# A change to a kernel

A Trainium2 kernel in raw Bass. Each change is traced through the code before it is run; then its result is given, and at the end why.

## The inputs

From the reference program:

~~~python
kernel_name = 'mk_decoder_preln_d1_seqx_r2_1687d3'
~~~

The reference program's inputs, by name, type and shape:

~~~text
x: float32 [16, 100, 512]
ctx_768: float32 [16, 722, 384]
L0_attn_Wq: float32 [512, 512]
L0_attn_bq: float32 [512]
L0_attn_Wk: float32 [512, 512]
L0_attn_bk: float32 [512]
L0_attn_Wv: float32 [512, 512]
L0_attn_bv: float32 [512]
L0_attn_Wo: float32 [512, 512]
L0_attn_bo: float32 [512]
L0_xattn_q_w: float32 [512, 512]
L0_xattn_q_b: float32 [512]
L0_xattn_kv_w: float32 [384, 1024]
L0_xattn_kv_b: float32 [1024]
L0_xattn_proj_w: float32 [512, 512]
L0_xattn_proj_b: float32 [512]
L0_ffn_gate_w: float32 [8, 512]
L0_ffn_gate_b: float32 [8]
L0_ffn_expert_w: float32 [8, 512, 512]
L0_ffn_expert_b: float32 [8, 512]
~~~

## The kernel

This version passes the check below. Parts that the changes do not touch are left out, as marked.

~~~python
from contextlib import ExitStack
import concourse.bass as bass
import numpy as np
from concourse import mybir
F32 = mybir.dt.float32
F16 = mybir.dt.float16
ALU = mybir.AluOpType
ACT = mybir.ActivationFunctionType
AXIS = mybir.AxisListType
P = 128
B, L, D = 16, 100, 512
LC, DC = 722, 384
H, DH = 16, 32
E = 8
T = B * L
KD, KC = D // P, DC // P
HT = P // DH
CT = 6
CW = 121
LCP = CT * CW
HC = LC // 2
HP = LCP // 2
TT = (T + P - 1) // P
TLAST = T - (TT - 1) * P
WSCALE = 32.0
PSCALE = 1.0 / (WSCALE * WSCALE)
SOFT = PSCALE / float(np.sqrt(DH))
EPS = 1e-5
MASKED = -1e30
BANK = 512
# ... lines 31 to 45 left out
    ["X2T", "CV1", "CQ"],
    ["CV2", "CV3"],
    ["CV4"],
    ["CV5"],
# ... lines 50 to 64 stand in the diff
        return len(names), sum(c in SPLIT for c in names)
    def _before(self, which):
        every = [c for step in STEP_CHUNKS for c in step]
# ... lines 68 to 75 stand in the diff
        head = every - 2
        if isinstance(self.n, int):
            start = self._before(0)
        else:
            start = 2 * head + (0 if self.odd else every)
        return (start + self.order.index(chunk)) % 2
    def done(self, chunk):
        return self._before(0) + self.order.index(chunk) + 1
    def high_done(self, chunk):
        return self._before(1) + sum(c in SPLIT for c in self.order[:self.order.index(chunk) + 1])
    def all_before(self):
        return self._before(0)
def build_layer(nc, x, ctx, sWq, sbq, sWk, sbk, sWv, sbv, sWo, sbo, cWq, cbq, cWkv, cbkv, cWp, cbp,
                gW, gb, eW, eb, rope, x2_dram, out):
    with ExitStack() as stack:
        def sb(name, shape, dt=F32):
            return stack.enter_context(nc.sbuf_tensor(name, shape, dt))
        def sem(name):
            return stack.enter_context(nc.semaphore(name))
# ... lines 95 to 98 left out
        ident = sb("ident", [P, P])
# ... lines 100 to 105 left out
        half = sb("half", [P, 1])
# ... lines 107 to 119 left out
        c_raw = sb("c_raw", [CW, CT, DC])
        c_flat = c_raw[:].rearrange("p t c -> p (t c)")
        s_sc = c_flat[0:L, 0:H * L].rearrange("q (g c) -> q g c", g=4)
        s_scT = s_sc.bitcast(F16)
        s_max, s_sum, s_rinv = sb("s_max", [L, H]), sb("s_sum", [L, H]), sb("s_rinv", [L, H])
# ... lines 125 to 131 stand in the diff
        c_rinv = sb("c_rinv", [L, H])
        c_out = sb("c_out", [L, D])
        arena = sb("arena", [P, 2, H, LC], F16)
        stack_k = [arena[0:3 * DH, i] for i in range(2)]
        flat32 = arena[:].rearrange("p a h c -> p (a h c)").bitcast(F32)
        psum = stack.enter_context(nc.psum_tensor("psum", [P, 8, BANK], F32))
# ... lines 138 to 140 left out
        const_loaded, setup_done, ident_done = sem("const_loaded"), sem("setup_done"), sem("ident_done")
        bias_ready_T, bias_done = sem("bias_ready_T"), sem("bias_done")
        raw_loaded = [sem(f"raw_loaded{i}") for i in range(5)]
        raw2_loaded = sem("raw2_loaded")
        wT_ready, wT_high, wT_low = sem("wT_ready"), sem("wT_high"), sem("wT_low")
        w_high, w_low = sem("w_high"), sem("w_low")
        x_loaded, ctx_loaded = sem("x_loaded"), sem("ctx_loaded")
        chunk_ready, chunk_high, chunk_out = sem("chunk_ready"), sem("chunk_high"), sem("chunk_out")
        bn_done, stats_done, ln_shift, ln_rstd, norm_done = (
            sem(n) for n in ("bn_done", "stats_done", "ln_shift", "ln_rstd", "norm_done"))
        x_biased = sem("x_biased")
        qk_rotated, qk_high, qk_split = (sem(n) for n in ("qk_rotated", "qk_high", "qk_split"))
        cq_high, cq_split = sem("cq_high"), sem("cq_split")
        s_max_done, s_shifted, s_exp, s_sum_done, s_rinv_done, s_out_done = (
            sem(n) for n in ("s_max_done", "s_shifted", "s_exp", "s_sum_done", "s_rinv_done", "s_out_done"))
        cq_stacked = [sem(f"cq_stacked{c}") for c in range(HT)]
        k_stacked = [sem(f"k_stacked{c}") for c in range(HT)]
        score_ready, max_done, bias_ready, exp_done = (
            sem(n) for n in ("score_ready", "max_done", "bias_ready", "exp_done"))
        pT_ready, pT_high, pT_low, pT_out, head_done = (
            sem(n) for n in ("pT_ready", "pT_high", "pT_low", "pT_out", "head_done"))
        c_rinv_done, c_summed, c_out_done = sem("c_rinv_done"), sem("c_summed"), sem("c_out_done")
        bv_high, bv_split, bv_ready, bv_folded = (sem(n) for n in ("bv_high", "bv_split", "bv_ready", "bv_folded"))
        x2_stored = sem("x2_stored")
        wait_over = sem("wait_over")
        def wait_alone(engine, semaphore, value):
            engine.wait_ge(semaphore, value)
            if not isinstance(value, int):
                engine.sem_inc(wait_over, 1)
        def split3(pe, out_ap, pairs):
            last = None
            for i, (a, b) in enumerate(pairs):
                for j, (pa, pb) in enumerate(((0, 0), (0, 1), (1, 0))):
# ... lines 174 to 183 stand in the diff
        wT_e = [w_cross["q"], w_cross["p"]]
# ... lines 185 to 191 stand in the diff
        best = sb("best", [P, TT])
        g_now = sb("g_now", [P, 2, TT])
        gT_tok = c_flat[0:E, 0:TT * P].rearrange("e (t p) -> e t p", t=TT)
        e_bias = c_flat[0:E, TT * P:TT * P + D]
        y_zeroed, g_loaded = sem("y_zeroed"), sem("g_loaded")
# ... lines 197 to 212 stand in the diff
                body(2 * i + 1, 1, i, True)
                body(2 * i + 2, 0, i + 1, True)
            for e in range(E - 3, E):
# ... lines 216 to 236 stand in the diff
                n = min(P, T - t * P)
                sp.wait_ge(y_done, TT * (E - 1) + t + 1)
# ... lines 239 to 245 stand in the diff
                pe.wait_ge(e_low, c - 1)
            for o in range(KD):
# ... lines 248 to 352 stand in the diff
            def step(op):
                op.then_inc(route, 1)
                done[0] += 1
# ... lines 356 to 369 stand in the diff
            step(dve.tensor_tensor(gates, gates, over(best), ALU.mult))
            dve.wait_ge(rank_set, E)
            for i in range(2):
                src = gates if i == 0 else tie
                step(dve.tensor_reduce(best[:], src, AXIS.X, ALU.max))
# ... lines 375 to 377 left out
                if i == 0:
                    step(dve.tensor_tensor(picked, first, over(best), ALU.is_equal))
                    step(dve.scalar_tensor_tensor(tie, picked, -4.0, gates, ALU.mult, ALU.add))
                else:
                    step(dve.tensor_tensor(first, first, over(best), ALU.is_equal))
                    step(dve.tensor_tensor(picked, picked, first, ALU.add))
            step(dve.tensor_tensor(gates, gates, picked, ALU.mult))
# ... lines 385 to 411 stand in the diff
            body(Iteration(0, False, tail=False))
            with engine.Fori(0, (peel_from - 1) // 2) as i:
                body(Iteration(2 * i + 1, True))
                body(Iteration(2 * i + 2, False))
            for n in range(peel_from, B):
# ... lines 417 to 421 left out
        def load_ctx(sp, m):
            full = CT - 1
            sp.dma_start(c_raw[:, 0:full], ctx[m, 0:full * CW].rearrange("(t p) c -> p t c", p=CW))\
              .then_inc(ctx_loaded, 16)
            sp.dma_start(c_raw[0:LC - full * CW, full], ctx[m, full * CW:LC]).then_inc(ctx_loaded, 16)
        def sync_iteration(sp, it):
            n, m = it.n, it.n + 1
# ... lines 429 to 434 stand in the diff
            if it.prep:
                odd_m = not it.odd
                if not (isinstance(n, int) and n == B - 2):
                    wait_alone(sp, chunk_out, it.done("OP"))
# ... lines 439 to 441 left out
                wait_alone(sp, chunk_out, it.done(f"CK{2 * KD - 1}"))
                for c in range(HT):
                    for r, part in enumerate((0, 0, 1)):
                        sp.dma_start(stack_k[odd_m][DH * r:DH * (r + 1), c::HT],
                                     split_k[DH * c:DH * (c + 1), part]).then_inc(k_stacked[c], 16)
                wait_alone(sp, cq_split, m + 1)
                for c in range(HT):
# ... lines 449 to 454 stand in the diff
            for i, b in enumerate((sbq, sbk, cbq, cbkv[0:D], sbv, cbkv[D:2 * D])):
                sp.dma_start(b_rows[KD * i:KD * (i + 1)], b.rearrange("(m p) -> m p", p=P)).then_inc(const_loaded, 16)
            for dst, b in ((b_so, sbo), (b_cp, cbp)):
                sp.dma_start(dst[:], b.partition_broadcast(L)).then_inc(const_loaded, 16)
            sp.dma_start(g_bias[:], gb.partition_broadcast(P)).then_inc(const_loaded, 16)
# ... lines 460 to 476 left out
        def pe_chunk(pe, it, name):
# ... lines 478 to 480 left out
            done = it.done(name)
            if not (isinstance(done, int) and done <= 2):
                pe.wait_ge(chunk_out, done - 2)
            last = None
            kind, i = name[:2], int(name[2:]) if name[2:].isdigit() else 0
            if name in ("X1T", "X2T"):
                pe.wait_ge(norm_done, 2 * m + (1 if name == "X1T" else 2))
                for k in range(KD):
                    last = pe.transpose(f[:, k * L:(k + 1) * L], x_norm[:, k * P:(k + 1) * P], ident[0:L, 0:L])
            elif name in ("SQ", "SK", "CQ"):
                pe.wait_ge(chunk_out, it.done("X2T" if name == "CQ" else "X1T"))
                w = w_cross["q"] if name == "CQ" else w_self[name[1].lower()]
                for o in range(KD):
                    last = split3(pe, f[:, o * L:(o + 1) * L],
                                  [(lambda p, k=k: w[:, k, p, o * P:(o + 1) * P], lambda p, k=k: xT[:, p, k])
                                   for k in range(KD)])
            elif name == "SV":
                last = split3(pe, f[0:L, 0:D], [(lambda p, k=k: xT[:, p, k], lambda p, k=k: w_self["v"][:, k, p])
                                                for k in range(KD)])
            elif kind == "SS":
                pe.wait_ge(qk_split, 2 * m + 2)
                rows = slice(DH * i, DH * (i + 1))
                for o in range(KD):
                    for c, (a, b) in enumerate(((QHIGH, KHIGH), (QHIGH, KLOW), (QLOW, KHIGH))):
                        last = pe.matmul(f[0:L, o * L:(o + 1) * L], split_qk[rows, a, o], split_qk[rows, b, o],
                                         start=c == 0, stop=c == 2)
            elif kind == "SP":
                pe.wait_ge(s_exp, 2 * m + i // 2 + 1)
                for j in range(4):
                    last = pe.transpose(f[0:L, j * L:(j + 1) * L], s_sc[:, i, j * L:(j + 1) * L], ident[0:L, 0:L])
            elif kind == "SO":
                pe.wait_ge(chunk_out, it.done("SP3"))
                for j in range(H // 2):
                    h = H // 2 * i + j
                    for p in range(2):
                        c = (p * 4 + h // 4) * L
                        last = pe.matmul(f[0:L, j * 2 * DH:(j + 1) * 2 * DH], s_scT[:, h % 4, c:c + L],
                                         sv[:, h].rearrange("k p d -> k (p d)"), start=p == 0, stop=p == 1)
            elif name in ("OT", "TT"):
# ... lines 520 to 524 left out
                for k in range(KD):
                    last = pe.transpose(f[:, k * L:(k + 1) * L], src[:, k * P:(k + 1) * P], ident[0:L, 0:L])
            elif name in ("OP", "TP"):
                pe.wait_ge(chunk_out, it.done("OT" if name == "OP" else "TT"))
                w = w_self["o"] if name == "OP" else w_cross["p"]
                last = split3(pe, f[0:L, 0:D], [(lambda p, k=k: oT[:, p, k], lambda p, k=k: w[:, k, p])
                                                for k in range(KD)])
            elif kind == "CX":
                pe.wait_ge(ctx_loaded, 16 * 2 * (m + 1))
                k, hf = i // 2, i % 2
                for j in range(3):
                    last = pe.transpose(f[:, j * CW:(j + 1) * CW], c_raw[:, 3 * hf + j, k * P:(k + 1) * P],
                                        ident[0:CW, 0:CW])
            elif kind == "CK":
                pe.wait_ge(chunk_out, it.done("CX5"))
                o, hf = i // 2, i % 2
# ... lines 541 to 546 stand in the diff
                              [(lambda p, k=k: cT[:, k, p, i * CW:(i + 1) * CW],
                                lambda p, k=k: w_kv[:, k, p, D:2 * D]) for k in range(KC)])
            last.then_inc(chunk_ready, 1)
        def pe_scores(pe, n, odd, h):
# ... lines 551 to 553 left out
            if h < HT:
                pe.wait_ge(k_stacked[h], 16 * 3 * (n + 1))
                pe.wait_ge(cq_stacked[h], 16 * 3 * (n + 1))
            for hf in range(2):
                last = pe.matmul(score[h % 2][0:L, hf, 0:HC], stack_q[odd][:, h],
                                 stack_k[odd][:, h, hf * HC:(hf + 1) * HC], start=True, stop=True)
            last.then_inc(score_ready, 1)
        def pe_head_out(pe, n, odd, h):
            pe.wait_ge(pT_out, H * n + h + 1)
            o = OCOL + 2 * DH * (h % 2)
            for t in range(CT):
                for p in range(2):
                    last = pe.matmul(pT[0:L, h % 4 // 2, o:o + 2 * DH], probT[:, p, t * L:(t + 1) * L],
                                     cv[odd][:, t, h].rearrange("k p d -> k (p d)"),
                                     start=t + p == 0, stop=t + p == CT)
            last.then_inc(head_done, 1)
        def pe_transpose_probs(pe, n, h):
# ... lines 571 to 574 left out
            for t in range(CT):
                last = pe.transpose(pT[0:CW, t // 3, (t % 3) * L:(t % 3 + 1) * L],
                                    prob[h % 2][:, t * CW:(t + 1) * CW], ident[0:L, 0:L])
            last.then_inc(pT_ready, 1)
# ... lines 579 to 600 left out
        def _(pe):
            pe.wait_ge(ident_done, 2)
            pe.wait_ge(const_loaded, 16 * 10)
            pe.transpose(psum[:, 7, 0:6 * KD], b_rows[:], ident[0:6 * KD, 0:6 * KD]).then_inc(bias_ready_T, 1)
            raw = flat32[:, 0:5 * KD * D].rearrange("p (w k f) -> p w k f", w=5, k=KD)
            for i in range(4 * KD):
# ... lines 607 to 612 left out
                for o in range(KD):
                    last = pe.transpose(psum[:, i % 8, o * P:(o + 1) * P], raw[:, w, o, k * P:(k + 1) * P], ident[:])
                last.then_inc(wT_ready, 1)
# ... lines 616 to 626 left out
        def act_chunk(act, it, name):
# ... lines 628 to 630 left out
            act.wait_ge(chunk_ready, it.done(name))
            kind, i = name[:2], int(name[2:]) if name[2:].isdigit() else 0
# ... lines 633 to 641 left out
            elif kind == "CX":
                op = act.activation(cT[:, i // 2, 0, (i % 2) * HP:(i % 2 + 1) * HP], f[:, 0:HP], ACT.Copy)
            elif kind == "CK":
                if i == 0 and not (isinstance(it.n, int) and it.n < 0):
                    for c in range(HT):
# ... lines 647 to 652 stand in the diff
        def act_exp(act, n, odd, h):
            act.wait_ge(bias_ready, H * n + h + 1)
            act.activation(prob[h % 2][:, 0:LC].rearrange("q (a k) -> q a k", a=2), score[h % 2][0:L, :, 0:HC],
                           ACT.Exp, bias=c_bias[:, int(odd), h:h + 1], scale=SOFT,
# ... lines 657 to 682 left out
        def _(act):
# ... lines 684 to 689 left out
            act.activation(w_cross["q"][:, :, 0], raw[:, 4], ACT.Copy, scale=WSCALE).then_inc(w_high, 1)
            act.wait_ge(raw2_loaded, 16 * 2)
            act.activation(w_cross["p"][:, :, 0], raw[:, 0], ACT.Copy, scale=WSCALE).then_inc(w_high, 1)
            kv = flat32[:, KD * D:KD * D + KC * 2 * D].rearrange("p (k f) -> p k f", k=KC)
            act.activation(w_kv[:, :, 0], kv, ACT.Copy, scale=WSCALE).then_inc(w_high, 1)
# ... lines 695 to 697 left out
        def dve_chunk(dve, it, name):
# ... lines 699 to 701 left out
            kind, i = name[:2], int(name[2:]) if name[2:].isdigit() else 0
            if name in SPLIT:
                dve.wait_ge(chunk_high, it.high_done(name))
            else:
                dve.wait_ge(chunk_ready, it.done(name))
            def low(dst, src, high):
                return dve.tensor_tensor(dst, src, high, ALU.subtract)
# ... lines 709 to 733 left out
            elif name == "OP":
                dve.wait_ge(x_biased, 2 * m + 1)
                if not (isinstance(n, int) and n < 1):
                    dve.wait_ge(x2_stored, 16 * n)
                op = dve.scalar_tensor_tensor(x_mid[odd_m][:], f[0:L, 0:D], PSCALE, x_in[:], ALU.mult, ALU.add)
            elif name == "TP":
                buf = x_mid[not it.odd]
                dve.wait_ge(x_biased, 2 * n)
                op = dve.scalar_tensor_tensor(buf[:], f[0:L, 0:D], PSCALE, buf[:], ALU.mult, ALU.add)
            elif kind == "CX":
                c = slice((i % 2) * HP, (i % 2 + 1) * HP)
                op = low(cT[:, i // 2, 1, c], f[:, 0:HP], cT[:, i // 2, 0, c])
            elif kind == "CK":
# ... lines 747 to 752 stand in the diff
        def dve_max(dve, n, odd, h):
            g = H * n + h
            dve.wait_ge(score_ready, g + 1)
            if not (isinstance(g, int) and g < 2 * H):
# ... lines 757 to 771 left out
        def dve_heads_sum(dve, n, group):
            dve.wait_ge(head_done, H * n + 4 * group + 4)
            parts = pT[0:L, :, OCOL:OCOL + 4 * DH].rearrange("q a (b p d) -> q a b p d", p=2, d=DH)
            return dve.tensor_reduce(
                c_out[:, 4 * DH * group:4 * DH * (group + 1)].rearrange("q (a b d) -> q a b d", a=2, b=2),
                parts.rearrange("q a b p d -> q a b d p"), AXIS.X, ALU.add)
        def dve_stats(dve, src, count):
            if not (isinstance(count, int) and count < 1):
                dve.wait_ge(ln_shift, 2 * count)
# ... lines 781 to 790 stand in the diff
                    dve.tensor_reduce(s_sum[:, 8 * i:8 * i + 8],
                                      s_sc[:, 2 * i:2 * i + 2].rearrange("q g (j k) -> q (g j) k", j=4),
                                      AXIS.X, ALU.add).then_inc(s_sum_done, 1)
                    if i == 1:
                        dve.wait_ge(s_sum_done, 2 * m + 2)
                        dve.reciprocal(s_rinv[:].rearrange("q (o g) -> q g o", g=HT),
                                       s_sum[:].rearrange("q (g o) -> q g o", g=HT)).then_inc(s_rinv_done, 1)
# ... lines 798 to 823 left out
        def dve_prep(dve, it, name):
            dve_chunk(dve, it, name)
            if name[:2] == "SS":
                i = int(name[2])
                dve.wait_ge(chunk_out, it.done(name))
                dve.tensor_reduce(s_max[:, 4 * i:4 * i + 4], s_sc[:, i].rearrange("q (j k) -> q j k", j=4),
                                  AXIS.X, ALU.max).then_inc(s_max_done, 1)
            if name == "OP":
                dve.wait_ge(chunk_out, it.done("OP"))
                dve_stats(dve, x_mid[not it.odd][:], 2 * (it.n + 1) + 1)
        @block.vector
        def _(dve):
            raw = flat32[:, 0:5 * KD * D].rearrange("p (w k f) -> p w k f", w=5, k=KD)
            dve.memset(ident[:], 0.0).then_inc(ident_done, 1)
            dve.memset(mask[:], 0.0).then_inc(setup_done, 1)
            dve.memset(c_raw[96:CW, CT - 1], 0.0).then_inc(setup_done, 1)
            for i in range(2):
                last = dve.memset(prob[i][:, LC:LCP], 0.0)
            last.then_inc(setup_done, 1)
            dve.memset(half[:], -0.5).then_inc(setup_done, 1)
            for e in range(E):
                dve.memset(rank[:, e:e + 1], float(E - e)).then_inc(rank_set, 1)
# ... lines 846 to 854 left out
            for i in range(4 * KD):
                dve.wait_ge(wT_high, i + 1)
                w = w_self["qkvo"[i // KD]]
                dve.scalar_tensor_tensor(w[:, i % KD, 1], psum[:, i % 8], WSCALE, w[:, i % KD, 0],
                                         ALU.mult, ALU.subtract).then_inc(wT_low, 1)
# ... lines 860 to 871 left out
        def pool_norm(pool, src, count, x_bias):
            wait_alone(pool, stats_done, count + 1)
            pool.tensor_scalar(shift[0:L, 0:1], moments[0:L, 0:1], -1.0, None, ALU.mult).then_inc(ln_shift, 1)
            pool.tensor_scalar(shift[0:L, 1:2], moments[0:L, 1:2], EPS, None, ALU.add).then_inc(ln_shift, 1)
            pool.wait_ge(ln_shift, 2 * count + 2)
            pool.tensor_tensor(rstd[0:L], shift[0:L, 1:2], half[0:L], ALU.pow).then_inc(ln_rstd, 1)
# ... lines 878 to 881 left out
            pool.tensor_tensor(src, src, x_bias[:], ALU.add).then_inc(x_biased, 1)
# ... lines 883 to 886 left out
        def pool_iteration(pool, it):
            n, m = it.n, it.n + 1
            begun = not (isinstance(n, int) and n <= 0)
            if it.prep:
                for i, name in enumerate(("SQ", "SK")):
                    tmp = (tmp_q, tmp_k)[i]
                    pool.wait_ge(chunk_out, it.done(name))
# ... lines 894 to 901 left out
                    else:
                        pool.tensor_copy(split_qk[:, KHIGH], tmp_k[:]).then_inc(qk_high, 1)
                        pool.wait_ge(qk_high, m + 1)
                        pool.tensor_tensor(split_qk[:, KLOW], tmp_k[:], split_qk[:, KHIGH], ALU.subtract)\
                            .then_inc(qk_split, 1)
            if begun:
                pool.wait_ge(c_rinv_done, n)
                pool.wait_ge(pT_out, H * n + 1) if it.cross else pool.wait_ge(c_summed, 1)
# ... lines 910 to 915 stand in the diff
                    scores = s_sc[:, g].rearrange("q (j k) -> q j k", j=4)
                    pool.tensor_tensor(scores, scores, s_max[:, 4 * g:4 * g + 4].unsqueeze(2).to_broadcast([L, 4, L]),
                                       ALU.subtract).then_inc(s_shifted, 1)
                for i in range(2):
                    pool.wait_ge(s_rinv_done, m + 1)
                    pool.wait_ge(chunk_out, it.done(f"SO{i}"))
                    heads = s_out[:, i * D // 2:(i + 1) * D // 2].rearrange("q (h d) -> q h d", h=H // 2)
                    pool.tensor_tensor(heads, heads, s_rinv[:, i * H // 2:(i + 1) * H // 2].unsqueeze(2)
                                       .to_broadcast([L, H // 2, DH]), ALU.mult).then_inc(s_out_done, 1)
                pool_norm(pool, x_mid[not it.odd][:], 2 * m + 1, b_cp)
                wait_alone(pool, chunk_out, it.done("CQ"))
# ... lines 927 to 930 left out
        def _(pool):
            pool.wait_ge(ident_done, 1)
            pool.affine_select(out=ident[:], in_=ident[:], compare_op=ALU.not_equal, fill=1.0, base=0,
                               pattern=[[-1, P]], channel_multiplier=1).then_inc(ident_done, 1)
            pool.wait_ge(setup_done, 4)
            pool.affine_select(out=mask[:], in_=mask[:], compare_op=ALU.is_ge, fill=MASKED, base=0,
                               pattern=[[-1, L]], channel_multiplier=1).then_inc(setup_done, 1)
# ... lines 938 to 944 stand in the diff
        "L0_ffn_expert_b"]
def rotation_table():
    i = np.arange(DH // 2, dtype=np.float32)
    theta = np.arange(L, dtype=np.float32)[None, :] * np.power(np.float32(10000.0), -2.0 * i / DH,
# ... lines 949 to 966 left out
~~~

## The check

Each version is built for the chip and then run in the instruction-level simulator with its race detector on. The run must end, and the outputs must be finite and agree with the reference within bounds. A version can fail by a data race, a semaphore race, a deadlock, NaN or inf, wrong values, a read of memory that it has not written, or a refusal by the build. The simulator fills memory that was never written with NaN and refuses most reads of bytes that still belong to an earlier tile.

## Change 1, to the kernel above

~~~diff
--- before.py
+++ after.py
@@ -50,15 +50,23 @@
 ]
 EXP_STEPS = (5, 6)
 SUM_STEPS = (6, 7)
+EARLY = 11
+FFN_CHUNKS = {
+    B - 1: {0: ["FG0", "FW0"], 1: ["FW1"], 2: ["FW2"], 3: ["FW3"], **{t + 3: [f"FX{t}"] for t in range(EARLY)}},
+    B: {0: ["FL0"], 15: [f"FX{t}" for t in range(EARLY, TT)] + ["FL1"]},
+}
 PE_ORDER = "S0OT123"
 ACT_ORDER = "0PE123"
 DVE_ORDER = "M0L123"
 SPLIT = ("X1T", "SV", "SP0", "SP1", "SP2", "SP3", "OT", "X2T", "TT") + tuple(
-    [f"CX{c}" for c in range(6)] + [f"CK{c}" for c in range(8)] + [f"CV{c}" for c in range(6)])
+    [f"CX{c}" for c in range(6)] + ["FG0"] + [f"FW{k}" for k in range(KD)] + [f"FX{t}" for t in range(TT)] + [f"CK{c}" for c in range(8)] + [f"CV{c}" for c in range(6)])
 class Iteration:
     def __init__(self, n, odd, cross=True, prep=True, tail=True):
         self.n, self.odd, self.cross, self.prep, self.tail = n, odd, cross, prep, tail
         self.steps = [[c for c in step if (tail if c in ("TT", "TP") else prep)] for step in STEP_CHUNKS]
+        if isinstance(n, int):
+            for step, chunks in FFN_CHUNKS.get(n, {}).items():
+                self.steps[step] = self.steps[step] + chunks
         self.order = [c for step in self.steps for c in step]
     @staticmethod
     def _count(names):
@@ -68,8 +76,9 @@
         head = self._count([c for c in every if c not in ("TT", "TP")])[which]
         each = self._count(every)[which]
         if isinstance(self.n, int):
+            last = ["TT", "TP"] + [c for step in FFN_CHUNKS[B - 1].values() for c in step]
             return 0 if self.n < 0 else head if self.n == 0 else (
-                2 * head + (min(self.n, B - 1) - 1) * each + (self.n - B + 1 > 0) * self._count(["TT", "TP"])[which])
+                2 * head + (min(self.n, B - 1) - 1) * each + (self.n - B + 1 > 0) * self._count(last)[which])
         return 2 * head + (self.n - 1) * each
     def bank(self, chunk):
         every = sum(len(s) for s in STEP_CHUNKS)
@@ -125,7 +134,8 @@
         oT = xT
         cT = sb("cT", [P, KC, 2, LCP], F16)
         split_k = sb("split_k", [P, 2, KD, LC], F16)
-        cv = [sb(f"cv{i}", [CW, CT, H, 2, DH], F16) for i in range(2)]
+        cv_all = [sb(f"cv{i}", [P, CT * H * 2 * DH], F16) for i in range(2)]
+        cv = [c[0:CW].rearrange("k (t h p d) -> k t h p d", t=CT, h=H, p=2) for c in cv_all]
         prob = [sb(f"prob{i}", [L, LCP]) for i in range(2)]
         probT = sb("probT", [CW, 2, CT * L], F16)
         c_max, c_bias, c_sum = (sb(n, [L, 2, H]) for n in ("c_max", "c_bias", "c_sum"))
@@ -174,10 +184,13 @@
                     last = pe.matmul(out_ap, a(pa), b(pb), start=(i == 0 and j == 0),
                                      stop=(i == len(pairs) - 1 and j == 2))
             return last
-        xT3 = arena[:].rearrange("p a h c -> p (a h c)")[:, 0:2 * KD * TT * P]\
-            .rearrange("p (s k t) -> p s k t", s=2, k=KD)
-        raw_e = [flat32[:, KD * TT * P + i * KD * D:KD * TT * P + (i + 1) * KD * D]
-                 .rearrange("p (o h) -> p o h", o=KD) for i in range(2)]
+        arena16 = arena[:].rearrange("p a h c -> p (a h c)")
+        xT3 = [(arena16[:, t * 2 * D:(t + 1) * 2 * D] if t < EARLY
+                else cv_all[0][:, 2 * KD * D + (t - EARLY) * 2 * D:2 * KD * D + (t - EARLY + 1) * 2 * D])
+               .rearrange("p (s k t) -> p s k t", s=2, k=KD) for t in range(TT)]
+        k_flat = split_k[:].rearrange("p s k c -> p (s k c)").bitcast(F32)
+        raw_e = [r.rearrange("p (o h) -> p o h", o=KD)
+                 for r in (k_flat[:, 5 * TT * E:5 * TT * E + KD * D], cv_all[0].bitcast(F32)[:, 0:KD * D])]
         self32 = w_self_all[:].rearrange("p w k s f -> p (w k s f)").bitcast(F32)
         y = self32[:, 0:TT * D].rearrange("p (t d) -> p t d", t=TT)
         y_norm = [self32[:, (TT + i) * D:(TT + i + 1) * D] for i in range(2)]
@@ -185,7 +198,6 @@
         stats3, moments3 = sb("stats3", [P, 2, 6]), sb("moments3", [P, TT, 2])
         rstd3, nmean3 = sb("rstd3", [P, TT]), sb("nmean3", [P, TT])
         g_raw, g_T, g_bias = x_in[0:E], sb("g_T", [P, 2, KD, E], F16), sb("g_bias", [P, E])
-        k_flat = split_k[:].rearrange("p s k c -> p (s k c)").bitcast(F32)
         gates, picked, first, tie, g_scaled = (
             k_flat[:, i * TT * E:(i + 1) * TT * E].rearrange("p (t e) -> p t e", e=E) for i in range(5))
         rank = sb("rank", [P, E])
@@ -197,16 +209,14 @@
         y_loaded = [sem(f"y_loaded{t}") for t in range(TT)]
         e_loaded = [sem(f"e_loaded{i}") for i in range(2)]
         f_bn, f_stats, f_half, f_rstd, f_norm = (sem(n) for n in ("f_bn", "f_stats", "f_half", "f_rstd", "f_norm"))
-        f_T, f_high, f_low = sem("f_T"), sem("f_high"), sem("f_low")
-        gT_ready, gT_high, gT_low = sem("gT_ready"), sem("gT_high"), sem("gT_low")
-        logits_ready, route, g_exp = sem("logits_ready"), sem("route"), sem("g_exp")
+        route, g_exp = sem("route"), sem("g_exp")
         tokT_ready, tokT_out, eb_ready, eb_out = (sem(n) for n in ("tokT_ready", "tokT_out", "eb_ready", "eb_out"))
         e_T, e_high, e_low = sem("e_T"), sem("e_high"), sem("e_low")
         g_now_set, y_ready, y_done, y_stored = (sem(n) for n in ("g_now_set", "y_ready", "y_done", "y_stored"))
         rank_set = sem("rank_set")
         last_it = Iteration(B, False, cross=False, prep=False)
-        ALL_CHUNKS = last_it.all_before() + 2
-        ROUTED = 21
+        ALL_CHUNKS = last_it.all_before() + len(last_it.order)
+        ROUTED = 20
         def experts(engine, body):
             body(0, 0, 0, True)
             with engine.Fori(0, (E - 4) // 2) as i:
@@ -216,21 +226,19 @@
                 body(e, e % 2, e // 2, e < E - 1)
         def load_expert(sp, e, odd):
             sp.dma_start(raw_e[odd], eW[e].rearrange("(o p) h -> p o h", p=P)).then_inc(e_loaded[odd], 16)
+        def load_y(sp, t):
+            n = min(P, T - t * P)
+            sp.wait_ge(x2_stored, 16 * ((t * P + n - 1) // L + 1))
+            if t == TT - 1:
+                sp.wait_ge(y_zeroed, 1)
+            sp.dma_start(y[0:n, t], x2_dram.rearrange("b l d -> (b l) d")[t * P:t * P + n]).then_inc(y_loaded[t], 16)
         def ffn_sync(sp):
             sp.wait_ge(chunk_out, ALL_CHUNKS)
-            sp.wait_ge(x2_stored, 16 * B)
-            sp.wait_ge(y_zeroed, 1)
-            sp.dma_start(g_raw, gW).then_inc(g_loaded, 16)
-            sp.dma_start(e_bias, eb).then_inc(g_loaded, 16)
-            for t in range(TT):
-                n = min(P, T - t * P)
-                sp.dma_start(y[0:n, t], x2_dram.rearrange("b l d -> (b l) d")[t * P:t * P + n]).then_inc(y_loaded[t], 16)
-                if t == 3:
-                    load_expert(sp, 0, 0)
-            load_expert(sp, 1, 1)
             def next_raw(e, odd, pair, more):
-                if not isinstance(e, int) or e < E - 2:
-                    wait_alone(sp, e_low, KD * (e + 1))
+                if isinstance(e, int) and e == 0:
+                    load_expert(sp, 2, 0)
+                elif not isinstance(e, int) or e < E - 2:
+                    wait_alone(sp, e_low, KD * e)
                     load_expert(sp, e + 2, odd)
             experts(sp, next_raw)
             for t in range(TT):
@@ -239,7 +247,7 @@
                 sp.dma_start(out.rearrange("b l d -> (b l) d")[t * P:t * P + n], y[0:n, t]).then_inc(y_stored, 16)
             sp.wait_ge(y_stored, 16 * TT)
         def pe_expert_T(pe, e, odd, pair, k):
-            c = KD * e + k
+            c = KD * (e - 1) + k
             if k == 0:
                 pe.wait_ge(e_loaded[odd], 16 * (pair + 1))
             if not (isinstance(c, int) and c < 2):
@@ -248,105 +256,69 @@
                 last = pe.transpose(psum[:, 4 + k % 2, o * P:(o + 1) * P], raw_e[odd][:, o, k * P:(k + 1) * P], ident[:])
             last.then_inc(e_T, 1)
         def ffn_tensor(pe):
-            pe.wait_ge(chunk_out, ALL_CHUNKS)
-            pe.wait_ge(g_loaded, 32)
-            for k in range(KD):
-                last = pe.transpose(psum[:, 7, k * E:(k + 1) * E], g_raw[:, k * P:(k + 1) * P], ident[0:E, 0:E])
-            last.then_inc(gT_ready, 1)
-            pe.wait_ge(gT_low, 1)
-            for t in range(TT):
-                pe.wait_ge(f_norm, t + 1)
-                if t >= 4:
-                    pe.wait_ge(f_low, t - 3)
-                for k in range(KD):
-                    last = pe.transpose(psum[:, t % 4, k * P:(k + 1) * P], y_norm[t % 2][:, k * P:(k + 1) * P], ident[:])
-                last.then_inc(f_T, 1)
-                if t >= 1:
-                    pe_logits(pe, t - 1)
-            pe_logits(pe, TT - 1).then_inc(logits_ready, 1)
-            for k in range(KD):
-                pe_expert_T(pe, 0, 0, 0, k)
-            pe.wait_ge(route, ROUTED)
-            for t in range(TT):
-                if t >= 4 and t % 4 == 0:
-                    pe.wait_ge(tokT_out, t // 4)
-                last = pe.transpose(psum[0:E, 6, (t % 4) * P:(t % 4 + 1) * P], gates[:, t], ident[:])
-                if t % 4 == 3 or t == TT - 1:
-                    last.then_inc(tokT_ready, 1)
-            for t in range(TT):
-                pe.wait_ge(tokT_out, t // 4 + 1)
+            def tile(e, odd, t):
+                c = TT * e + t
+                if not (isinstance(e, int) and c < 4):
+                    pe.wait_ge(y_done, c - 1 if t < 2 and not odd else c - 3)
+                split3(pe, psum[:, (t + odd) % 4, 0:D],
+                       [(lambda p, k=k: xT3[t][:, p, k], lambda p, k=k: wT_e[odd][:, k, p])
+                        for k in range(KD)]).then_inc(y_ready, 1)
+            def bias(t):
                 if t >= 2:
                     pe.wait_ge(eb_out, t - 1)
-                pe.matmul(psum[:, 2 + t % 2, 0:D], gT_tok[:, t], e_bias, start=True, stop=True).then_inc(eb_ready, 1)
+                pe.matmul(psum[:, 6 + t % 2, 0:D], gT_tok[:, t], e_bias, start=True, stop=True).then_inc(eb_ready, 1)
+            def expert_0():
+                for t in range(4):
+                    tile(0, 0, t)
+                    if t == 1:
+                        pe_expert_T(pe, 1, 1, 0, 0)
+                pe.wait_ge(route, ROUTED)
+                for t in range(TT):
+                    if t % 4 == 0 and t >= 8:
+                        pe.wait_ge(tokT_out, t // 4 - 1)
+                    last = pe.transpose(psum[0:E, 6 + t // 4 % 2, (t % 4) * P:(t % 4 + 1) * P], gates[:, t], ident[:])
+                    if t % 4 == 3 or t == TT - 1:
+                        last.then_inc(tokT_ready, 1)
+                for t in range(4, TT):
+                    tile(0, 0, t)
+                    if t % 3 == 1:
+                        pe_expert_T(pe, 1, 1, 0, t // 3)
+                    if t == 5:
+                        pe.wait_ge(tokT_out, (TT + 3) // 4)
+                    for b in bias_tiles(t):
+                        bias(b)
             def expert(e, odd, pair, more):
+                if isinstance(e, int) and e == 0:
+                    return expert_0()
                 for t in range(TT):
-                    c = TT * e + t
                     if t == 0:
-                        pe.wait_ge(e_low, KD * (e + 1))
-                    if not (isinstance(e, int) and c < 2):
-                        pe.wait_ge(y_done, c - 1)
-                    split3(pe, psum[:, (t + odd) % 4, 0:D],
-                           [(lambda p, k=k: xT3[:, p, k, t * P:(t + 1) * P], lambda p, k=k: wT_e[odd][:, k, p])
-                            for k in range(KD)]).then_inc(y_ready, 1)
+                        pe.wait_ge(e_low, KD * e)
+                    tile(e, odd, t)
                     if more and t % 3 == 1 and t // 3 < KD:
                         pe_expert_T(pe, e + 1, 1 - odd, pair + odd, t // 3)
-            pe.wait_ge(eb_out, TT)
+            pe.wait_ge(chunk_out, ALL_CHUNKS)
             experts(pe, expert)
-        def pe_logits(pe, t):
-            pe.wait_ge(f_low, t + 1)
-            return split3(pe, psum[:, 7, 64 + t * E:64 + (t + 1) * E],
-                          [(lambda p, k=k: xT3[:, p, k, t * P:(t + 1) * P], lambda p, k=k: g_T[:, p, k])
-                           for k in range(KD)])
+        def bias_tiles(t):
+            return range(2 * (t - 6), min(2 * (t - 5), TT)) if t >= 6 else ()
         def ffn_scalar(act):
-            act.wait_ge(gT_ready, 1)
-            act.activation(g_T[:, 0].rearrange("p k e -> p (k e)"), psum[:, 7, 0:KD * E], ACT.Copy, scale=WSCALE)\
-               .then_inc(gT_high, 1)
-            for t in range(TT):
-                act.wait_ge(f_T, t + 1)
-                act.activation(xT3[:, 0, :, t * P:(t + 1) * P], psum[:, t % 4].rearrange("p (k t) -> p k t", k=KD),
-                               ACT.Copy).then_inc(f_high, 1)
             def expert_high(e, odd, k):
-                act.wait_ge(e_T, KD * e + k + 1)
+                act.wait_ge(e_T, KD * (e - 1) + k + 1)
                 act.activation(wT_e[odd][:, k, 0], psum[:, 4 + k % 2], ACT.Copy, scale=WSCALE).then_inc(e_high, 1)
-            for k in range(KD):
-                expert_high(0, 0, k)
-            act.wait_ge(route, 3)
-            act.activation(gates, gates, ACT.Exp).then_inc(g_exp, 1)
-            for i in range((TT + 3) // 4):
-                act.wait_ge(tokT_ready, i + 1)
-                n = min(4, TT - 4 * i)
-                act.activation(gT_tok[:, 4 * i:4 * i + n].rearrange("e t p -> e (t p)"), psum[0:E, 6, 0:n * P],
-                               ACT.Copy).then_inc(tokT_out, 1)
-            experts(act, lambda e, odd, pair, more: [expert_high(e + 1, 1 - odd, k) for k in range(KD)] if more else None)
+            def expert(e, odd, pair, more):
+                for k in range(KD if more else 0):
+                    expert_high(e + 1, 1 - odd, k)
+                    if isinstance(e, int) and e == 0 and k == 0:
+                        act.wait_ge(route, 2)
+                        act.activation(gates, gates, ACT.Exp).then_inc(g_exp, 1)
+                        for i in range((TT + 3) // 4):
+                            act.wait_ge(tokT_ready, i + 1)
+                            n = min(4, TT - 4 * i)
+                            act.activation(gT_tok[:, 4 * i:4 * i + n].rearrange("e t p -> e (t p)"),
+                                           psum[0:E, 6 + i % 2, 0:n * P], ACT.Copy).then_inc(tokT_out, 1)
+            experts(act, expert)
         def ffn_vector(dve):
-            dve.wait_ge(chunk_out, ALL_CHUNKS)
-            dve.memset(y[TLAST:P, TT - 1], 0.0).then_inc(y_zeroed, 1)
-            dve.wait_ge(gT_high, 1)
-            dve.scalar_tensor_tensor(g_T[:, 1].rearrange("p k e -> p (k e)"), psum[:, 7, 0:KD * E], WSCALE,
-                                     g_T[:, 0].rearrange("p k e -> p (k e)"), ALU.mult, ALU.subtract)\
-               .then_inc(gT_low, 1)
-            for t in range(TT):
-                dve.wait_ge(y_loaded[t], 16)
-                if t >= 2:
-                    dve.wait_ge(f_stats, t - 1)
-                dve.bn_stats(stats3[:, t % 2], y[:, t]).then_inc(f_bn, 1)
-                dve.wait_ge(f_bn, t + 1)
-                dve.bn_aggr(moments3[:, t], stats3[:, t % 2]).then_inc(f_stats, 1)
-            def low(t):
-                dve.wait_ge(f_high, t + 1)
-                dve.tensor_tensor(xT3[:, 1, :, t * P:(t + 1) * P], psum[:, t % 4].rearrange("p (k t) -> p k t", k=KD),
-                                  xT3[:, 0, :, t * P:(t + 1) * P], ALU.subtract).then_inc(f_low, 1)
-            dve.wait_ge(f_rstd, 1)
-            for t in range(TT):
-                if t >= 2:
-                    dve.wait_ge(f_T, t - 1)
-                dve.tensor_scalar(y_norm[t % 2], y[:, t], nmean3[:, t:t + 1], rstd3[:, t:t + 1], ALU.add, ALU.mult)\
-                   .then_inc(f_norm, 1)
-                if t >= 1:
-                    low(t - 1)
-            low(TT - 1)
             def expert_low(e, odd, k):
-                dve.wait_ge(e_high, KD * e + k + 1)
+                dve.wait_ge(e_high, KD * (e - 1) + k + 1)
                 dve.scalar_tensor_tensor(wT_e[odd][:, k, 1], psum[:, 4 + k % 2], WSCALE, wT_e[odd][:, k, 0],
                                          ALU.mult, ALU.subtract).then_inc(e_low, 1)
             done = [0]
@@ -356,14 +328,9 @@
                 dve.wait_ge(route, done[0])
             def over(a):
                 return a[:].unsqueeze(2).to_broadcast([P, TT, E])
-            dve.wait_ge(logits_ready, 1)
-            step(dve.scalar_tensor_tensor(gates, psum[:, 7, 64:64 + TT * E].rearrange("p (t e) -> p t e", e=E),
-                                          1.0 / WSCALE, g_bias[:].unsqueeze(1).to_broadcast([P, TT, E]),
-                                          ALU.mult, ALU.add))
+            dve.wait_ge(chunk_out, ALL_CHUNKS)
             step(dve.tensor_reduce(best[:], gates, AXIS.X, ALU.max))
             step(dve.tensor_tensor(gates, gates, over(best), ALU.subtract))
-            for k in range(KD):
-                expert_low(0, 0, k)
             dve.wait_ge(g_exp, 1)
             step(dve.tensor_reduce(best[:], gates, AXIS.X, ALU.add))
             step(dve.reciprocal(best[:], best[:]))
@@ -385,27 +352,43 @@
             step(dve.tensor_scalar(g_scaled, gates, 1.0 / WSCALE, None, ALU.mult))
             step(dve.tensor_copy(g_now[:, 0], g_scaled[:, :, 0]))
             assert done[0] == ROUTED
-            for t in range(TT):
-                dve.wait_ge(eb_ready, t + 1)
-                dve.tensor_tensor(y[:, t], psum[:, 2 + t % 2, 0:D], y[:, t], ALU.add).then_inc(eb_out, 1)
+            def tile(e, odd, t):
+                dve.wait_ge(y_ready, TT * e + t + 1)
+                dve.scalar_tensor_tensor(y[:, t], psum[:, (t + odd) % 4, 0:D], g_now[:, odd, t:t + 1], y[:, t],
+                                         ALU.mult, ALU.add).then_inc(y_done, 1)
+            def expert_0():
+                for t in range(TT):
+                    tile(0, 0, t)
+                    if t % 3 == 1 and t // 3 < KD:
+                        expert_low(1, 1, t // 3)
+                    for b in bias_tiles(t):
+                        dve.wait_ge(eb_ready, b + 1)
+                        dve.wait_ge(y_done, b + 1)
+                        dve.tensor_tensor(y[:, b], psum[:, 6 + b % 2, 0:D], y[:, b], ALU.add).then_inc(eb_out, 1)
+                dve.wait_ge(eb_out, TT)
             def expert(e, odd, pair, more):
-                dve.wait_ge(y_done, TT * e) if not isinstance(e, int) or e > 0 else None
+                if isinstance(e, int) and e == 0:
+                    return expert_0()
+                dve.wait_ge(y_done, TT * e)
                 dve.tensor_copy(g_now[:, odd], g_scaled[:, :, e]).then_inc(g_now_set, 1)
-                dve.wait_ge(g_now_set, e + 1)
+                dve.wait_ge(g_now_set, e)
                 for t in range(TT):
-                    dve.wait_ge(y_ready, TT * e + t + 1)
-                    dve.scalar_tensor_tensor(y[:, t], psum[:, (t + odd) % 4, 0:D], g_now[:, odd, t:t + 1], y[:, t],
-                                             ALU.mult, ALU.add).then_inc(y_done, 1)
+                    tile(e, odd, t)
                     if more and t % 3 == 1 and t // 3 < KD:
                         expert_low(e + 1, 1 - odd, t // 3)
-            dve.wait_ge(eb_out, TT)
             experts(dve, expert)
-        def ffn_gpsimd(pool):
-            pool.wait_ge(f_stats, TT)
-            pool.tensor_scalar(nmean3[:], moments3[:, :, 0], -1.0, None, ALU.mult).then_inc(f_half, 1)
-            pool.tensor_scalar(rstd3[:], moments3[:, :, 1], EPS, None, ALU.add).then_inc(f_half, 1)
-            pool.wait_ge(f_half, 2)
-            pool.tensor_tensor(rstd3[:], rstd3[:], half[:].to_broadcast([P, TT]), ALU.pow).then_inc(f_rstd, 1)
+        def ffn_norm(pool, it, t):
+            pool.wait_ge(f_stats, t + 1)
+            pool.tensor_scalar(nmean3[:, t:t + 1], moments3[:, t, 0:1], -1.0, None, ALU.mult).then_inc(f_half, 1)
+            pool.tensor_scalar(rstd3[:, t:t + 1], moments3[:, t, 1:2], EPS, None, ALU.add).then_inc(f_half, 1)
+            pool.wait_ge(f_half, 2 * t + 2)
+            pool.tensor_tensor(rstd3[:, t:t + 1], rstd3[:, t:t + 1], half[:], ALU.pow).then_inc(f_rstd, 1)
+            pool.wait_ge(f_rstd, t + 1)
+            if t >= 2:
+                before = it if f"FX{t - 2}" in it.order else Iteration(B - 1, True, prep=False)
+                pool.wait_ge(chunk_out, before.done(f"FX{t - 2}"))
+            pool.tensor_scalar(y_norm[t % 2], y[:, t], nmean3[:, t:t + 1], rstd3[:, t:t + 1], ALU.add, ALU.mult)\
+                .then_inc(f_norm, 1)
         def pipeline(engine, body):
             peel_from = B - 3
             body(Iteration(-1, True, cross=False, tail=False))
@@ -429,6 +412,13 @@
             if it.tail:
                 wait_alone(sp, chunk_out, it.done("TP"))
                 sp.dma_start(x2_dram[n - 1], x_mid[1 if not it.odd else 0][:]).then_inc(x2_stored, 16)
+                if isinstance(n, int) and n == B - 1:
+                    sp.wait_ge(head_done, H * n)
+                    load_expert(sp, 1, 1)
+                    load_y(sp, EARLY - 1)
+                elif isinstance(n, int) and n == B:
+                    for t in range(EARLY, TT):
+                        load_y(sp, t)
             if it.prep and not (isinstance(n, int) and n == B - 2):
                 wait_alone(sp, chunk_out, it.done("SO1"))
                 load_ctx(sp, n + 2)
@@ -449,6 +439,16 @@
                     for r, slot in enumerate((QHIGH, QLOW, QHIGH)):
                         sp.dma_start(stack_q[odd_m][DH * r:DH * (r + 1), c::HT],
                                      split_qk[DH * c:DH * (c + 1), slot]).then_inc(cq_stacked[c], 16)
+            if isinstance(n, int) and n == B - 2:
+                for c in range(HT):
+                    sp.wait_ge(k_stacked[c], 16 * 3 * B)
+                sp.wait_ge(chunk_out, it.done("OP"))
+                load_expert(sp, 0, 0)
+                sp.dma_start(g_raw, gW).then_inc(g_loaded, 16)
+                for t in range(EARLY - 1):
+                    load_y(sp, t)
+                sp.wait_ge(g_loaded, 16)
+                sp.dma_start(e_bias, eb).then_inc(g_loaded, 16)
         @block.sync
         def _(sp):
             sp.dma_start(rope_t[:], rope).then_inc(const_loaded, 16)
@@ -541,6 +541,23 @@
                 last = split3(pe, f[:, 0:HC],
                               [(lambda p, k=k: w_kv[:, k, p, o * P:(o + 1) * P],
                                 lambda p, k=k: cT[:, k, p, hf * HC:(hf + 1) * HC]) for k in range(KC)])
+            elif kind == "FG":
+                pe.wait_ge(g_loaded, 16)
+                for k in range(KD):
+                    last = pe.transpose(f[:, k * E:(k + 1) * E], g_raw[:, k * P:(k + 1) * P], ident[0:E, 0:E])
+            elif kind == "FW":
+                pe.wait_ge(e_loaded[0], 16)
+                for o in range(KD):
+                    last = pe.transpose(f[:, o * P:(o + 1) * P], raw_e[0][:, o, i * P:(i + 1) * P], ident[:])
+            elif kind == "FX":
+                pe.wait_ge(f_norm, i + 1)
+                for k in range(KD):
+                    last = pe.transpose(f[:, k * P:(k + 1) * P], y_norm[i % 2][:, k * P:(k + 1) * P], ident[:])
+            elif kind == "FL":
+                pe.wait_ge(chunk_out, it.all_before() if i == 0 else it.done(f"FX{TT - 1}"))
+                for t in (range(EARLY) if i == 0 else range(EARLY, TT)):
+                    last = split3(pe, f[:, t * E:(t + 1) * E],
+                                  [(lambda p, k=k: xT3[t][:, p, k], lambda p, k=k: g_T[:, p, k]) for k in range(KD)])
             elif kind == "CV":
                 pe.wait_ge(chunk_out, it.done("CX5"))
                 last = split3(pe, f[0:CW, 0:D],
@@ -647,6 +664,12 @@
                         act.wait_ge(k_stacked[c], 16 * 3 * (it.n + 1))
                 op = act.activation(split_k[:, 0, i // 2, (i % 2) * HC:(i % 2 + 1) * HC], f[:, 0:HC],
                                     ACT.Identity, bias=b_part[:, 3, i // 2:i // 2 + 1])
+            elif kind == "FG":
+                op = act.activation(g_T[:, 0].rearrange("p k e -> p (k e)"), f[:, 0:KD * E], ACT.Copy, scale=WSCALE)
+            elif kind == "FW":
+                op = act.activation(wT_e[0][:, i, 0], f[:, 0:D], ACT.Copy, scale=WSCALE)
+            elif kind == "FX":
+                op = act.activation(xT3[i][:, 0].rearrange("p k t -> p (k t)"), f[:, 0:KD * P], ACT.Copy)
             elif kind == "CV":
                 op = act.activation(cv[not it.odd][:, i, :, 0], f[0:CW, 0:D].rearrange("k (h d) -> k h d", h=H), ACT.Copy)
             op.then_inc(chunk_high, 1)
@@ -747,6 +770,21 @@
                 c = slice((i % 2) * HC, (i % 2 + 1) * HC)
                 op = dve.scalar_tensor_tensor(split_k[:, 1, i // 2, c], f[:, 0:HC], b_part[:, 3, i // 2:i // 2 + 1],
                                               split_k[:, 0, i // 2, c], ALU.add, ALU.subtract)
+            elif kind == "FG":
+                op = dve.scalar_tensor_tensor(g_T[:, 1].rearrange("p k e -> p (k e)"), f[:, 0:KD * E], WSCALE,
+                                              g_T[:, 0].rearrange("p k e -> p (k e)"), ALU.mult, ALU.subtract)
+            elif kind == "FW":
+                op = dve.scalar_tensor_tensor(wT_e[0][:, i, 1], f[:, 0:D], WSCALE, wT_e[0][:, i, 0],
+                                              ALU.mult, ALU.subtract)
+            elif kind == "FX":
+                op = low(xT3[i][:, 1].rearrange("p k t -> p (k t)"), f[:, 0:KD * P],
+                         xT3[i][:, 0].rearrange("p k t -> p (k t)"))
+            elif kind == "FL":
+                t = slice(0, EARLY) if i == 0 else slice(EARLY, TT)
+                op = dve.scalar_tensor_tensor(gates[:, t], f[:, t.start * E:t.stop * E]
+                                              .rearrange("p (t e) -> p t e", e=E), 1.0 / WSCALE,
+                                              g_bias[:].unsqueeze(1).to_broadcast([P, t.stop - t.start, E]),
+                                              ALU.mult, ALU.add)
             elif kind == "CV":
                 op = low(cv[odd_m][:, i, :, 1], f[0:CW, 0:D].rearrange("k (h d) -> k h d", h=H), cv[odd_m][:, i, :, 0])
             op.then_inc(chunk_out, 1)
@@ -781,10 +819,24 @@
             dve.bn_stats(stats[0:L], src).then_inc(bn_done, 1)
             wait_alone(dve, bn_done, count + 1)
             dve.bn_aggr(moments[0:L], stats[0:L]).then_inc(stats_done, 1)
+        def ffn_stats(dve, t):
+            dve.wait_ge(y_loaded[t], 16)
+            if t >= 2:
+                dve.wait_ge(f_stats, t - 1)
+            dve.bn_stats(stats3[:, t % 2], y[:, t]).then_inc(f_bn, 1)
+            dve.wait_ge(f_bn, t + 1)
+            dve.bn_aggr(moments3[:, t], stats3[:, t % 2]).then_inc(f_stats, 1)
         def dve_iteration(dve, it):
             n, m = it.n, it.n + 1
             begun = not (isinstance(n, int) and n <= 0)
             for h in range(H):
+                if isinstance(n, int) and n == B - 1 and h < EARLY:
+                    ffn_stats(dve, h)
+                    if h == 0:
+                        dve.memset(y[TLAST:P, TT - 1], 0.0).then_inc(y_zeroed, 1)
+                elif isinstance(n, int) and n == B and h == H - 1:
+                    for t in range(EARLY, TT):
+                        ffn_stats(dve, t)
                 if h in SUM_STEPS and it.prep:
                     i = SUM_STEPS.index(h)
                     dve.wait_ge(s_exp, 2 * m + i + 1)
@@ -910,6 +962,9 @@
                 heads = c_out[:].rearrange("q (h d) -> q h d", h=H)
                 pool.tensor_tensor(heads, heads, c_rinv[:].unsqueeze(2).to_broadcast([L, H, DH]), ALU.mult)\
                     .then_inc(c_out_done, 1)
+            if isinstance(n, int) and n >= B - 1:
+                for t in (range(EARLY) if n == B - 1 else range(EARLY, TT)):
+                    ffn_norm(pool, it, t)
             if it.prep:
                 for g in range(4):
                     pool.wait_ge(s_max_done, 4 * m + g + 1)
@@ -938,7 +993,6 @@
             pool.wait_ge(bv_folded, 2)
             pool_norm(pool, x_in[:], 0, b_so)
             pipeline(pool, lambda it: pool_iteration(pool, it))
-            ffn_gpsimd(pool)
 _INS = ["x", "ctx_768", "L0_attn_Wq", "L0_attn_bq", "L0_attn_Wk", "L0_attn_bk", "L0_attn_Wv", "L0_attn_bv",
         "L0_attn_Wo", "L0_attn_bo", "L0_xattn_q_w", "L0_xattn_q_b", "L0_xattn_kv_w", "L0_xattn_kv_b",
         "L0_xattn_proj_w", "L0_xattn_proj_b", "L0_ffn_gate_w", "L0_ffn_gate_b", "L0_ffn_expert_w",
~~~

### Trace

1. The hunks in order.
 - FFN_CHUNKS adds FG, FW, FX and FL chunks to iterations 15 and 16; SPLIT and `_before` follow it.
 - `cv_all` widens cv to 128 partitions. xT3 becomes a list over arena half 0 and the tail of `cv_all[0]`. raw_e moves to split_k and `cv_all[0]`.
 - Semaphores f_T, f_high, f_low, gT_* and logits_ready go; ROUTED becomes 20.
 - `ffn_sync` loses its loads, which move into iterations 14 to 16.
 - `ffn_tensor`, `ffn_scalar` and `ffn_vector` are rebuilt, with PSUM banks 0-3, 4-5 and 6-7. `ffn_norm` on Pool replaces `ffn_gpsimd`.
 - The new chunk kinds are added on PE, ACT and DVE; `ffn_stats` joins the DVE iteration.

2. Does the dict hold what it appears to hold? It reads `{0: ["FG0", "FW0"], 1: ["FW1"], 2: ["FW2"], 3: ["FW3"], **{t + 3: [f"FX{t}"] for t in range(EARLY)}}`. For t=0 the unpacked key is 3, and a later key replaces an earlier one in a Python dict, so key 3 holds only `["FX0"]`. "FW3" is in no step of any iteration. Counts stay consistent because `_before` reads the same dict: 4 + 11 = 15 extra chunks plus TT and TP. There is no hang from it. But for expert 0 `wT_e[0][:, 3, 0]` and `[:, 3, 1]` are written only by FW with i=3. wT_e[0] is `w_cross["q"]`, so slot k=3 still holds the cross-attention query weight when `tile(0, 0, t)` multiplies all four k. Expert 0 is wrong and finite for every token routed to it.

3. Iteration 14 loads. `sp.wait_ge(chunk_out, it.done("OP"))` precedes `load_expert(sp, 0, 0)` into k_flat floats 520 to 2568 of 2888. split_k's last readers are the stacking DMAs, and `k_stacked[c]` at 48*16 covers all of them. g_raw overwrites x_in after DVE's OP read it. y overlays the self weights, whose last use is that OP; y and y_norm together take 7680 of 8192 floats. These close.

4. Can `load_y`'s waits be met by mixed stores? For t=9 the value is 16*13, while 14 stores have been issued. DVE's OP waits `x2_stored, 16 * n`, which is 224 at n=14, and sp waits for OP, so all 14 have landed. For t=10 the value is 16*15 at n=15, and for t=11 and 12 it is 16*16 at n=16; each is the full count. No partial count can pass.

5. Iteration 15. `sp.wait_ge(head_done, H * n)` at 240 covers every head of iteration 14, the last reader of cv[0]; iteration 15 reads cv[1]. raw_e[1] takes f16 columns 0 to 4096 and xT3[11], xT3[12] take 4096 to 6144 of 6144. xT3[0..10] ends at 11264 of arena half 0's 11552 elements. Iteration 15 scores from half 1, and the FX transposes follow iteration 14's matmuls on PE, where matmuls complete in order. This closes.

6. Now the removed waits. The old PE code began with `pe.wait_ge(g_loaded, 32)`, covering both g_raw and e_bias. The new loads are `sp.dma_start(g_raw, gW)`, then `sp.wait_ge(g_loaded, 16)`, then `sp.dma_start(e_bias, eb).then_inc(g_loaded, 16)`. The only PE wait on that semaphore is in FG: `pe.wait_ge(g_loaded, 16)`, met by g_raw alone. So who waits for 32? The reader is `pe.matmul(psum[:, 6 + t % 2, 0:D], gT_tok[:, t], e_bias, ...)`. Its waits are `eb_out` and, at t == 5, `tokT_out` at 4. tokT_out covers gT_tok only.

7. Is there an indirect path? sp has no later wait on g_loaded. ALL_CHUNKS counts chunk_out, and no chunk reads e_bias. PE waits `e_loaded[1]` before the expert 1 transposes, and that load is issued on the same SP queue after e_bias. The Trainium skill's DMA page states that completion is not FIFO per issuing engine, and that a later DMA's full count says nothing about an earlier one's other engines. e_bias spans 8 partitions, so up to 8 engines carry it independently. That path gives no order, so the DMA write of `c_flat[0:8, 1664:2176]` and the PE read are unordered on every schedule. In time the DMA probably lands long before, so the values themselves would be right.

8. Placement of e_bias otherwise: s_sc ends at column 1600, and the last ctx was consumed by CX before CK7, which sp awaited. No clash there.

9. PSUM in the tail. Tiles use banks `(t + odd) % 4`. For c=13 (e=1, t=0) the bank is 1, last used by c=9, and the wait is y_done 10. For c=26 the bank is 0, last used by c=24, and the wait is 25. For c=27 the bank is 1, last used by c=25, and the wait is 26. Bias banks 6 and 7 follow tokT_out 4. Banks 4 and 5 carry the expert transposes with `e_low, c - 1`. These close.

10. Could the tail hang? PE issues tiles 0 to 3 before `route`, and DVE reaches them after routing. ACT does expert_high for k=0, the Exp and the four gT copies before k=1, matching PE's order. Route steps lose the logits step, so 21 becomes 20. `next_raw` loads expert 2 for e=0, whose e_loaded[0] wait is 32; expert 3 waits e_low 4. No cycle appears.

11. Pool. `ffn_norm` reads y after f_stats and reuses y_norm after FX(t-2) through `before.done`; t=11 and 12 use iteration 15's order. The ops are SBUF only, legal for GpSimd. Placement of TT and TP in STEP_CHUNKS is in left-out lines, and nothing printed contradicts it.

12. Weighing. Two faults stand: the unawaited e_bias load and the lost FW3. Both are certain. The race is met when the bias matmul runs, before any output is compared; the wrong expert 0 would show only in that comparison. The forecast is a reported race on e_bias, with wrong values as the close second should the detector take same-queue DMAs as ordered.

Verdict before the run: it fails with a data race (chance of passing: 3 in 100).

### Result

The version failed with a semaphore race.

~~~text
SemaphoreRace: The program ends on core 0 but no engine of the core is ordered after these semaphore increments. Wait for each on core 0 before the program ends (a plain Pool drain also waits for Pool's own DMAs):
  semaphore $165 g_loaded: SP (I-382) (incremented it to 32)
~~~

## Trying a fix

Steps 6 and 7 found it: semaphore $165 `g_loaded` reaches 32 by the SP increment I-382, the `e_bias` load, and nothing waits for it. PE must wait before its bias matmuls. Step 2's overwritten "FW3" also stands; moving the FX keys to `t + 4` restores it.

~~~diff
--- before.py
+++ after.py
@@ -53,5 +53,5 @@
 EARLY = 11
 FFN_CHUNKS = {
-    B - 1: {0: ["FG0", "FW0"], 1: ["FW1"], 2: ["FW2"], 3: ["FW3"], **{t + 3: [f"FX{t}"] for t in range(EARLY)}},
+    B - 1: {0: ["FG0", "FW0"], 1: ["FW1"], 2: ["FW2"], 3: ["FW3"], **{t + 4: [f"FX{t}"] for t in range(EARLY)}},
     B: {0: ["FL0"], 15: [f"FX{t}" for t in range(EARLY, TT)] + ["FL1"]},
 }
@@ -286,4 +286,5 @@
                     if t == 5:
                         pe.wait_ge(tokT_out, (TT + 3) // 4)
+                        pe.wait_ge(g_loaded, 32)
                     for b in bias_tiles(t):
                         bias(b)
~~~

The wait for 32 at t == 5 precedes the first bias matmul at t == 6 and orders PE after both loads. With `t + 4` the FX keys run from 4 to 14, so all four FW chunks exist, and `_before`, banks and ALL_CHUNKS count 16 extra chunks in iteration 15. The DMA needs nothing from PE's tail, so no cycle appears. The risk is a left-out step rule, or a value or race fault that the first message hid. Chance of passing: 84 in 100.

The patched version passed the check.

The run confirms that the patched version passes, without the semaphore race and without one hidden behind it; it was not run on a chip. The wait for 32 cures the fault, ordering PE before the first bias matmul. The two edits ran together, so neither is proven alone. The second restores "FW3" and gives up one step of earliness for each FX chunk of iteration 15: FX10 moves from step 13 to 14.

## Why change 1 failed

The rule comes from the message: before the program ends, some engine must be ordered after every DMA's semaphore increment. The two waits left on the semaphore, SP's and FG's, both stop at 16. Before the change PE's `pe.wait_ge(g_loaded, 32)` at the head of `ffn_tensor` gave the order, for the increment and for the data.

The second fault has its own rule: in a Python dict display a later equal key replaces the earlier one, so the unpacked key 3 removed `["FW3"]`. No run showed its wrong values.

On a chip a stale read is unlikely. No wait on `g_loaded` orders the load before that matmul, but PE first waits for `e_loaded[1]`, whose later load on the SP queue spans 128 partitions and so all 16 engines. The Trainium skill's DMA page says each engine's semaphore increment lands only after that engine's earlier writes, so the full count there covers `e_bias` too. This is inferred; not run.

The trace in hindsight. Steps 6 and 7 found the real cause, the load of `e_bias` that nothing waits for. Step 7's "That path gives no order" goes too far: the page's warning has a later DMA on one engine, while the expert 1 load runs on all 16, each posting its increment after its earlier writes. Step 12 went wrong: it forecast "a reported race on e_bias" as a data race and considered only wrong values as the alternative. Having written in step 7 that "sp has no later wait on g_loaded", it did not ask what an increment to 32 with no waiter means by itself. The message reports that and no data race on `e_bias`, so "unordered on every schedule" did not become the reported failure.

Step 9's numbers hold on recount: for c = 13, bank 1 was last used by c = 9 and the wait is `c - 3` = 10; c = 26 and c = 27 wait for 25 and 26. Step 2's second fault, the lost "FW3", is real by Python's dict rule; the patched version removes it by moving the unpacked keys to `t + 4`.

To carry over. When a rewrite moves a DMA and deletes the block that waited for it, list every increment of its semaphore and check that some engine is ordered after each, as a wait for the final total does; a DMA's increment that no engine is ordered after when the program ends is a semaphore race here, even apart from the data it guards.
